# A change to a kernel

A Trainium2 kernel in raw Bass. Each change is traced through the code before it is run; then its result is given, and at the end why.

## The inputs

From the reference program:

~~~python
kernel_name = 'mk_prb_d1_jaxref_r8_0dc7c0'
_drawn_inputs = setup_inputs
def setup_inputs(seed: int=0):
    np.random.seed(seed)
    _w = jnp.asarray
    def _L0_attn_setup():
        import jax, jax.numpy as jnp
        import numpy as np
        HEADS = 16
        DIM_HEAD = 64
        RMS_EPS = 1e-12
        key = jax.random.key(seed)
        k1, k2, k3 = jax.random.split(key, 3)
        b, n, dim = (2, 256, 128)
        dim_inner = HEADS * DIM_HEAD
        x = jax.random.normal(k1, (b, n, dim), dtype=jnp.float32)
        gamma = jnp.ones((dim,), dtype=jnp.float32)
        w_qkv = jax.random.normal(k2, (dim, 3 * dim_inner), dtype=jnp.float32) * dim ** (-0.5)
        w_out = jax.random.normal(k3, (dim_inner, dim), dtype=jnp.float32) * dim_inner ** (-0.5)
        return {'x': x, 'gamma': gamma, 'w_qkv': w_qkv, 'w_out': w_out}
    _L0_attn_in = _L0_attn_setup()
    def _L0_ffn_setup():
        import jax, jax.numpy as jnp
        import numpy as np
        B, S, D, F, E = (2, 256, 128, 512, 8)
        LN_EPS = 1e-05
        def _layer_norm(x, gamma, beta):
            mu = jnp.mean(x, axis=-1, keepdims=True)
            var = jnp.mean(jnp.square(x - mu), axis=-1, keepdims=True)
            return (x - mu) * jax.lax.rsqrt(var + LN_EPS) * gamma + beta
        key = jax.random.key(seed)
        ks = jax.random.split(key, 8)
        def xavier(k, shape):
            fan_in, fan_out = (shape[-1], shape[-2])
            a = jnp.sqrt(6.0 / (fan_in + fan_out))
            return jax.random.uniform(k, shape, jnp.float32, -a, a)
        return {'tgt': jax.random.normal(ks[0], (B, S, D), jnp.float32), 'Wr': xavier(ks[1], (E, D)), 'br': jnp.zeros((E,), jnp.float32), 'W1': xavier(ks[2], (E, F, D)), 'b1': jnp.zeros((E, F), jnp.float32), 'W2': xavier(ks[3], (E, D, F)), 'b2': jnp.zeros((E, D), jnp.float32), 'gamma': jnp.ones((D,), jnp.float32), 'beta': jnp.zeros((D,), jnp.float32)}
    _L0_ffn_in = _L0_ffn_setup()
    _d = {'L0_attn_x': _L0_attn_in['x'], 'L0_attn_gamma': _L0_attn_in['gamma'], 'L0_attn_w_qkv': _L0_attn_in['w_qkv'], 'L0_attn_w_out': _L0_attn_in['w_out'], 'L0_ffn_Wr': _L0_ffn_in['Wr'], 'L0_ffn_br': _L0_ffn_in['br'], 'L0_ffn_W1': _L0_ffn_in['W1'], 'L0_ffn_b1': _L0_ffn_in['b1'], 'L0_ffn_W2': _L0_ffn_in['W2'], 'L0_ffn_b2': _L0_ffn_in['b2'], 'L0_ffn_gamma': _L0_ffn_in['gamma'], 'L0_ffn_beta': _L0_ffn_in['beta']}
    _x0 = _d['L0_attn_x']
    _d['L0_attn_x'] = jax.random.normal(jax.random.fold_in(jax.random.key(seed), 1), (4, 1024, 128), dtype=_x0.dtype)
    del _x0
    return _d
def setup_inputs(seed=0):
    import zlib
    import numpy as np
    out = dict(_drawn_inputs(seed))
    spreads = {'L0_attn_gamma': (1.0, 0.2),
     'L0_ffn_br': (0.0, 0.1),
     'L0_ffn_b1': (0.0, 0.1),
     'L0_ffn_b2': (0.0, 0.1),
     'L0_ffn_gamma': (1.0, 0.2),
     'L0_ffn_beta': (0.0, 0.1)}
    factors = {}
    for name, (base, spread) in spreads.items():
        noise = np.random.default_rng([zlib.crc32(name.encode()), seed]).standard_normal(out[name].shape)
        drawn = base * np.exp(spread * noise) if base else spread * noise
        out[name] = jnp.asarray(drawn.astype(out[name].dtype))
    for name, factor in factors.items():
        out[name] = (out[name] * factor).astype(out[name].dtype)
    return out
~~~

## The kernel

This version passes the check below. Parts that the changes do not touch are left out, as marked.

~~~python
from contextlib import ExitStack
import concourse.bass as bass
from concourse import mybir
# ... lines 4 to 9 stand in the diff
I32 = mybir.dt.int32
U32 = mybir.dt.uint32
P = 128
BANK = 512
LN_EPS = 1e-5
RMS_EPS = 1e-12
TINY = 1e-30
MASKED = -1e30
def attention_and_experts(nc, x, attn_gamma, w_qkv, w_out, w_router, b_router,
                          w1, b1, w2, b2, ffn_gamma, ffn_beta, out):
    BATCH, SEQ, D = x.shape
    EXPERTS, FF, _ = w1.shape
    HEAD = 64
    HEADS = w_out.shape[0] // HEAD
    PAIRS = HEADS // 2
    TILES = SEQ // P
    ALL_TILES = BATCH * TILES
    GROUP = BANK // P
    FT = FF // P
    SCALE = float(HEAD) ** -0.5
# ... lines 30 to 32 left out
    with ExitStack() as whole:
        def sb(ctx, name, shape, dt=F32):
            return ctx.enter_context(nc.sbuf_tensor(name, shape, dt))
        def ps(ctx, name, shape, dt=F32):
            return ctx.enter_context(nc.psum_tensor(name, shape, dt))
        def sem(name):
            return whole.enter_context(nc.semaphore(name))
# ... lines 40 to 43 left out
        ident = sb(whole, "ident", [P, P])
# ... lines 45 to 51 left out
        RT = ALL_TILES // REGIONS
        REGION = 2 * RT + EXPERTS - 1
        SORTED = REGIONS * REGION
        sorted_x = nc.dram_tensor("sorted_x", [SORTED * P, D], F32).ap()
# ... lines 56 to 87 left out
        waited = sem("waited")
# ... lines 89 to 99 left out
        def qkv_weights(sp, hp):
            src = w_qkv.rearrange("d (s h c) -> d s h c", s=3, c=P)
            sp.dma_start(w_raw[:], src[:, :, bass.ds(hp, 1)].rearrange("d s h c -> d (s h) c")
                         ).then_inc(qkv_loaded, 16)
        with ExitStack() as ph1:
            LOAD = 3
# ... lines 106 to 124 left out
            before = sb(ph1, "before", [P, EXPERTS, EXPERTS])
# ... lines 126 to 149 left out
            base = sb(ph1, "base", [P, EXPERTS])
            ends = sb(ph1, "ends", [P, EXPERTS])
            small = sb(ph1, "small", [P, EXPERTS, EXPERTS])
            slot = sb(ph1, "slot", [P, RT, EXPERTS])
# ... lines 154 to 158 left out
            rows = w2_raw[:, 0:2].rearrange("p a b -> p (a b)")[:, 0:2 * LOAD * D].rearrange(
# ... lines 160 to 163 left out
            bank = [ps(ph1, f"bank{i}", [P, BANK]) for i in range(4)]
# ... lines 165 to 212 left out
            with nc.Block() as block:
                @block.sync
                def _(sp):
                    for b in range(BATCH):
                        sp.dma_start(acc[:, b * TILES:(b + 1) * TILES],
                                     x_tiles[:, b * TILES:(b + 1) * TILES]).then_inc(x_loaded[b], 16)
                    qkv_weights(sp, 0)
                    sp.wait_ge(set_up, 1)
                    flat = sorted_x.rearrange("(p a) d -> p (a d)", p=P)
                    width = SORTED * P // 13
                    for i in range(13):
                        sp.dma_start(flat[:, i * width:(i + 1) * width], zeros[:]).then_inc(zeroed, 16)
                    src = sorted_x.rearrange("(j p) d -> p j d", p=P)
                    def load(m, slot):
                        sp.wait_ge(rows_turned, m * LOAD + 1)
                        sp.dma_start(rows[:, slot], src[:, bass.ds(m * LOAD, LOAD)]).then_inc(rows_loaded[slot], 16)
                    sp.wait_ge(turned, units.index(("w2", 1)) + 1)
                    loads = REGION // LOAD
                    for r in range(REGIONS):
                        sp.wait_ge(scattered[r], 16 * 2 * RT)
# ... lines 233 to 243 left out
                def _(pool):
# ... lines 245 to 253 left out
                    pool.affine_select(out=ident[:], in_=ident[:], pattern=[[1, P]], compare_op=ALU.is_equal,
                                       fill=0.0, base=0, channel_multiplier=-1).then_inc(set_up, 1)
                    pool.affine_select(out=earlier[:], in_=earlier[:], pattern=[[1, P]], compare_op=ALU.is_gt,
                                       fill=0.0, base=0, channel_multiplier=-1).then_inc(set_up, 1)
                    pool.affine_select(out=before[:], in_=before[:], pattern=[[1, EXPERTS], [-1, EXPERTS]],
                                       compare_op=ALU.is_gt, fill=0.0, base=0,
                                       channel_multiplier=0).then_inc(set_up, 1)
# ... lines 261 to 270 left out
                def _(act):
# ... lines 272 to 277 left out
                    half = EXPERTS * FT // 2
                    for i in range(2):
                        act.dma_start(w1_raw[:, i * half:(i + 1) * half],
                                      w1_src[:, i * half:(i + 1) * half]).then_inc(w1_loaded[i], 16)
                    act.dma_start(w2_raw[:], w2.rearrange("e d f -> d e f")).then_inc(w2_loaded, 16)
                    act.dma_start(b2_all[:], b2.partition_broadcast(P)).then_inc(b2_loaded, 16)
                    def normed(b):
                        act.wait_ge(xn_ready, b + 1)
                        if b >= 2:
                            act.wait_ge(turned, units.index(("n", (b - 1) * per_batch - 1)) + 1)
                        for t in range(TILES):
                            ins = act.activation(nrm[:, b % 2, t], xn[:, b * TILES + t], ACT.Copy,
                                                 scale=nscale[:, b * TILES + t:b * TILES + t + 1])
                        ins.then_inc(nrm_ready, 1)
                    def evacuate(u):
                        kind, n = units[u]
                        src = bank[u % 4]
                        act.wait_ge(turned, u + 1)
                        cols = slice(n * BANK, (n + 1) * BANK)
                        if kind == "w1":
                            act.activation(w1T_hi[:, n], src[:], ACT.Copy).then_inc(act_read, 1)
                        elif kind == "n":
                            act.activation(nT[:, cols], src[:], ACT.Copy, scale=agamma[:, 0:1])
                            act.activation(nT_hi[:, cols], src[:], ACT.Copy,
                                           scale=agamma[:, 0:1]).then_inc(act_read, 1)
                        elif kind == "wr":
                            act.activation(wrT[:], src[:, 0:EXPERTS], ACT.Copy).then_inc(bank_free[u % 4], 1)
                        elif kind == "xn":
                            if n >= 2:
                                act.wait_ge(logits_done, n - 1)
                            act.activation(xnT[:, n % 2], src[:], ACT.Copy).then_inc(bank_free[u % 4], 1)
                        elif kind == "w2":
                            act.activation(w2T[:, n].rearrange("p f d -> p (f d)"), src[:],
                                           ACT.Copy).then_inc(bank_free[u % 4], 1)
                        elif kind == "b1":
                            act.activation(b1T[:], src[:, 0:EXPERTS * FT], ACT.Copy).then_inc(bank_free[u % 4], 1)
# ... lines 314 to 348 left out
                    def rows_to_hi(j, k):
                        act.wait_ge(rows_turned, j + 1 + (LOAD + 1))
                        act.activation(rowsT_hi[:, k % 2], turned_rows[k % 2], ACT.Copy).then_inc(rows_hi, 1)
                    act.wait_ge(set_up, 7)
                    act.sem_inc(waited, 1)
# ... lines 354 to 357 left out
                def _(dve):
# ... lines 359 to 363 left out
                    dve.sem_inc(rows_turned, LOAD + 1)
                    dve.sem_inc(expert_copied, 4)
                    for n in range(RESULTS):
                        dve.sem_inc(expert_stored[n], 16)
# ... lines 368 to 394 left out
                    def lower(u):
                        kind, n = units[u]
                        src = bank[u % 4]
# ... lines 398 to 400 left out
                        if kind == "w1":
                            dve.tensor_tensor(w1T_lo[:, n], src[:], w1T_hi[:, n].bitcast(F32),
                                              ALU.subtract).then_inc(bank_free[u % 4], 1)
                        else:
                            cols = slice(n * BANK, (n + 1) * BANK)
                            dve.scalar_tensor_tensor(out=nT_lo[:, cols], in0=src[:], scalar=agamma[:, 0:1],
                                                     in1=nT_hi[:, cols].bitcast(F32), op0=ALU.mult,
                                                     op1=ALU.subtract).then_inc(bank_free[u % 4], 1)
                    def router(r):
                        over = [P, RT, EXPERTS]
                        shape4 = [P, RT, EXPERTS, EXPERTS]
                        dve.wait_ge(logits_done, (r + 1) * RT // GROUP)
# ... lines 413 to 428 left out
                        dve.tensor_tensor(gap[:], two[:, 1], two[:, 0], ALU.subtract).then_inc(exp_asked, 1)
# ... lines 430 to 484 left out
                    dve.sem_inc(set_up, 1)
# ... lines 486 to 488 left out
                    def rows_to_lo(j, k):
                        dve.wait_ge(rows_hi, j + 1)
                        dve.tensor_tensor(rowsT_lo[:, k % 2], turned_rows[k % 2], rowsT_hi[:, k % 2].bitcast(F32),
                                          ALU.subtract).then_inc(rows_split, 1)
                    def step(j, k, i):
# ... lines 494 to 499 left out
                        if has(j, i, 0):
                            dve.wait_ge(hidden_done, j + 1)
                            dve.tensor_copy(hidden[:, k % 2], bank[k % 2][:]).then_inc(hidden_copied, 1)
                        if has(j, i, -2):
                            dve.wait_ge(expert_stored[(k - 2) % RESULTS], times(k - 2, i, RESULTS) * 16 + 16)
                            dve.wait_ge(expert_out, j - 1)
                            dve.tensor_tensor(result[:, (k - 2) % RESULTS], obank[k % 2][:],
                                              b2_all[:, bass.ds(e, 1)].rearrange("p e d -> p (e d)"),
                                              ALU.add).then_inc(expert_copied, 1)
                    expert_steps(dve, step)
                @block.tensor
                def _(pe):
                    def turn(u):
# ... lines 513 to 515 left out
                        dst = bank[u % 4]
# ... lines 517 to 532 left out
                        else:
                            b = n // per_batch
                            pe.wait_ge(xn_ready if kind == "xn" else nrm_ready, b + 1)
                            for q in range(GROUP):
                                t = n * GROUP + q
                                src = xn[:, t] if kind == "xn" else nrm[:, b % 2, t % TILES]
# ... lines 539 to 578 left out
                    pe.sem_inc(waited, 1)
                    tile_experts = {}
                    def turn_rows(j, k, i):
                        slot = k // LOAD % 2
                        if k % LOAD == 0:
                            pe.wait_ge(rows_loaded[slot], times(k, i, 2 * LOAD) * 16 + 16)
                        pe.transpose(turned_rows[k % 2], rows[:, slot, k % LOAD], ident[:]).then_inc(rows_turned, 1)
# ... lines 586 to 618 left out
                    expert_steps(pe, step)
        wout_loaded = sem("wout_loaded")
        wqk_hi_done = sem("wqk_hi_done")
        wqk_split = sem("wqk_split")
        mask_zeroed = sem("mask_zeroed")
# ... lines 624 to 643 stand in the diff
        y_added = sem("y_added")
        stored = sem("stored")
        small2_loaded = sem("small2_loaded")
        group_taken = sem("group_taken")
        gathered = sem("gathered")
        x_again = sem("x_again")
        comb_step = sem("comb_step")
# ... lines 651 to 658 stand in the diff
            probs = sb(ph2, "probs", [P, RING, BANK])
            p_hi = sb(ph2, "p_hi", [P, RING, BANK], F32R)
            p_lo = sb(ph2, "p_lo", [P, RING, BANK], F32R)
            heads = sb(ph2, "heads", [HEAD + 1, 2, SEQ])
# ... lines 663 to 672 stand in the diff
            places = sb(ph2, "places", [P, 2 * GROUP], U32)
            two_y = sb(ph2, "two_y", [P, 2 * GROUP, D])
            x_row = sb(ph2, "x_row", [P, GROUP, D])
            gstat = sb(ph2, "gstat", [P, GROUP, 6])
            gmom = sb(ph2, "gmom", [P, GROUP, 2])
            gvar = sb(ph2, "gvar", [P, 3, GROUP])
            gsc = sb(ph2, "gsc", [P, 4, GROUP])
            max_ps = ps(ph2, "max_ps", [P, 2, BANK])
            score_ps = [ps(ph2, f"score_ps{i}", [P, BANK]) for i in range(2)]
            head_ps = ps(ph2, "head_ps", [P, SEQ])
            misc_ps = [ps(ph2, f"misc_ps{i}", [P, BANK]) for i in range(2)]
            chunks = [(half, j, max(half * BANK, j * P))
                      for half, keys in ((0, (0, 3, 1, 2)), (1, (0, 7, 1, 6, 2, 5, 4, 3))) for j in keys]
            LAST = [3, 11]
# ... lines 687 to 700 stand in the diff
            COMBINE_STEPS = 11 + RSQRT_STEPS
            Y_AT = [6, 9, 10]
            y_units = [(0, 3), (3, 3), (6, 2)]
            CUT = 11
            MISC_KINDS = ("project", "shift", "y")
            TAKEN_LATER = {"project_lo": "project", "add": "y"}
            def beside(g, c, last):
                order, at = [], g * CH + c
# ... lines 709 to 735 stand in the diff
                if (g, c) in COMBINE_AT:
                    order.append(("combine", COMBINE_AT.index((g, c)), 0))
                if g == G - 3 and c == 10 and not last:
                    order.append(("weights", 0, 0))
                if at >= LAG:
                    order.append(("pv", (at - LAG) // CH, (at - LAG) % CH))
                return order
            def numbered(order, n):
                out_, place = [], {}
                for o in order:
                    if o[0] in MISC_KINDS:
                        place[o] = n
                        out_.append((*o, n))
                        n += 1
                    elif o[0] in TAKEN_LATER:
                        out_.append((*o, place[(TAKEN_LATER[o[0]], *o[1:])]))
                    else:
                        out_.append((*o, None))
                return out_
# ... lines 755 to 762 stand in the diff
            first_units = misc_units(before_loop)
            MISC0 = len(first_units)
            def plan(last):
                order = []
                for at in range(CUT, G * CH + (LAG if last else CUT)):
                    order += beside(at // CH, at % CH, last)
                if last:
                    order += [(kind, G - 1, n) for n in range(len(y_units)) for kind in ("y", "add")]
                return numbered(order, MISC0)
# ... lines 772 to 786 stand in the diff
                return hp * (G * 2) + (g * 2 + half)
            def n_y(hp, g, n):
                return hp * (G * len(y_units)) + (g * len(y_units) + n)
            def n_batch(hp, p):
# ... lines 791 to 796 left out
            with nc.Block() as block:
                @block.sync
                def _(sp):
                    def out_weights(hp):
                        src = w_out.rearrange("(h s c) d -> c h s d", s=2, c=HEAD)
                        sp.dma_start(wo[0:HEAD, :, 0:D], src[:, bass.ds(hp, 1)].rearrange("c h s d -> c (h s) d")
                                     ).then_inc(wout_loaded, 16)
                    def copies(hp, p):
                        i = p % 2
                        sp.wait_ge(hi_done, n_batch(hp, p) * 8 + 8)
                        for s in range(2):
                            k_hi, q_hi = k_a[i][s][0:HEAD, :].bitcast(F32), q_a[i][s][0:HEAD, :].bitcast(F32)
                            sp.dma_start(k_a[i][s][HEAD:P, :].bitcast(F32), k_hi).then_inc(copies_done, 16)
# ... lines 810 to 819 stand in the diff
                                sp.wait_ge(group_taken, hp + 1)
                                sp.dma_start(x_row[:], x_tiles[:, bass.ds(hp * GROUP, GROUP)]).then_inc(x_again, 16)
                            if o[0] == "project" and o[1] == BATCH - 1 and o[2] == 5 and not last:
                                sp.wait_ge(misc_ready, n_misc(hp, o[3]) + 1)
                                qkv_weights(sp, hp + 1)
                            if o[0] == "y" and o[1:3] == (G - 1, len(y_units) - 1) and not last:
                                sp.wait_ge(misc_ready, n_misc(hp, o[3]) + 1)
                                out_weights(hp + 1)
                        if last:
                            sp.wait_ge(comb_step, PAIRS * COMBINE_STEPS)
                            for p in range(BATCH):
                                sp.wait_ge(y_added, n_y(hp, 2 * p + 1, len(y_units) - 1) + 3)
                                sp.dma_start(out_tiles[:, p * TILES:(p + 1) * TILES],
                                             acc[:, p * TILES:(p + 1) * TILES]).then_inc(stored, 16)
                            sp.wait_ge(stored, 16 * BATCH)
                    run(walk, sp)
# ... lines 836 to 857 stand in the diff
                                n = o[1] - 1
                                pool.wait_ge(group_taken, hp + 1)
                                pool.sem_inc(waited, 1)
                                pool.indirect_dma_start(
                                    two_y[:, n], None, sorted_y,
                                    bass.IndirectOffsetOnAxis(ap=places[:, n:n + 1], axis=0)).then_inc(gathered, 16)
                            if o[0] != "score":
                                continue
# ... lines 866 to 886 stand in the diff
                    act.sem_inc(probs_ready, 2)
                    act.sem_inc(heads_out[0], 1)
                    act.sem_inc(heads_out[1], 1)
                    def w_hi(hp):
                        act.wait_ge(qkv_loaded, hp * 16 + 16)
                        act.activation(wqk_hi[:], w_raw[:, 0:2], ACT.Copy).then_inc(wqk_hi_done, 1)
                    def project(hp, p, n, u):
                        i = p % 2
                        act.wait_ge(misc_ready, n_misc(hp, u) + 1)
                        src = misc_ps[u % 2]
                        if n < 4:
                            dst, cols = (q_a, k_a)[n // 2][i], slice(n % 2 * BANK, (n % 2 + 1) * BANK)
                            for s in range(2):
                                act.activation(dst[s][0:HEAD, cols], src[s * HEAD:(s + 1) * HEAD, :],
                                               ACT.Copy).then_inc(hi_done, 1)
                        else:
                            t = (n - 4) * GROUP
                            act.activation(v_hi[i][:, t:t + GROUP, :, 0:HEAD],
                                           src[:].rearrange("p (t s c) -> p t s c", s=2, c=HEAD),
# ... lines 906 to 914 stand in the diff
                            kind, g, c, u = o
                            if kind == "score":
                                half, j, q0 = chunks[c]
                                width = (half + 1) * BANK - q0
                                act.wait_ge(scores_ready, n_chunk(hp, g, c) + 1)
                                act.wait_ge(pv_done, n_chunk(hp, g, c) + 1)
                                for p in (probs, p_hi):
                                    ins = act.activation(p[:, (g * CH + c) % RING, 0:width],
                                                         score_ps[(g * CH + c) % 2][:, 0:width], ACT.Exp,
                                                         scale=SCALE)
# ... lines 925 to 931 left out
                            elif kind == "pv" and c in LAST:
                                half = LAST.index(c)
                                cols = slice(half * BANK, (half + 1) * BANK)
                                act.wait_ge(pv_done, n_chunk(hp, g, c) + 1 + RING)
                                act.activation(heads[:, g % 2, cols], head_ps[0:HEAD + 1, cols],
                                               ACT.Copy).then_inc(heads_out[half], 1)
                    run(walk, act)
                @block.vector
                def _(dve):
                    def w_lo(hp):
                        dve.wait_ge(wqk_hi_done, hp + 1)
                        dve.tensor_tensor(wqk_lo[:], w_raw[:, 0:2], wqk_hi[:].bitcast(F32),
                                          ALU.subtract).then_inc(wqk_split, 1)
                    def project(hp, p, n, u):
                        i = p % 2
                        if n >= 4:
                            t = (n - 4) * GROUP
                            dve.wait_ge(v_hi_done, n_batch(hp, p) * 2 + (n - 3))
                            dve.tensor_tensor(v_lo[i][:, t:t + GROUP],
                                              misc_ps[u % 2][:].rearrange("p (t s c) -> p t s c", s=2, c=HEAD),
                                              v_hi[i][:, t:t + GROUP, :, 0:HEAD].bitcast(F32),
                                              ALU.subtract).then_inc(v_done, 1)
                            return
                        cols = slice(n % 2 * BANK, (n % 2 + 1) * BANK)
                        src = misc_ps[u % 2]
                        for s in range(2):
                            dve.wait_ge(hi_done, n_batch(hp, p) * 8 + (n * 2 + s + 1))
                            hi = (q_a, k_a)[n // 2][i][s][0:HEAD, cols].bitcast(F32)
                            lo = q_a[i][s][HEAD:P, cols] if n < 2 else k_b[i][s][0:HEAD, cols]
# ... lines 961 to 991 stand in the diff
                            dve.wait_ge(small2_loaded, 32)
                            dve.wait_ge(x_again, hp * 16 + 16)
                            dve.tensor_copy(gsc[:, 0], mean[:, toks])
                            dve.tensor_copy(gsc[:, 1], rstd[:, toks])
# ... lines 996 to 1002 left out
                        elif part in (2, 3):
                            if part == 2:
                                dve.wait_ge(gathered, hp * (16 * 2 * GROUP) + 16 * 2 * GROUP)
# ... lines 1006 to 1012 left out
                        elif part == 5:
                            dve.sem_inc(waited, 1)
# ... lines 1015 to 1027 left out
                        else:
                            dve.tensor_tensor(x_row[:], x_row[:], fbeta[:].unsqueeze(1).broadcast_to(over),
                                              ALU.add).then_inc(comb_step, 1)
# ... lines 1031 to 1033 left out
                    def denominators(hp, g, n, u):
                        t0, tiles = y_units[n]
                        src = misc_ps[u % 2][:, 0:tiles * (D + 1)].rearrange("p (t d) -> p t d", t=tiles)
                        dve.wait_ge(misc_ready, n_misc(hp, u) + 1)
                        dve.reciprocal(rden[:, u % 2, 0:tiles], src[:, :, D]).then_inc(recip_done, 1)
                    def add_y(hp, g, n, u):
                        t0, tiles = y_units[n]
                        src = misc_ps[u % 2][:, 0:tiles * (D + 1)].rearrange("p (t d) -> p t d", t=tiles)
                        dve.wait_ge(recip_done, n_y(hp, g, n) + 1)
                        for t in range(tiles):
                            row = acc[:, g // 2 * TILES + t0 + t]
# ... lines 1045 to 1047 left out
                    dve.sem_inc(pv_done, RING)
                    dve.sem_inc(y_added, 2)
                    w_lo(0)
                    def walk(hp, order, last):
                        for o in order:
# ... lines 1053 to 1055 left out
                            elif kind == "project_lo":
                                project(hp, g, c, u)
                            elif kind == "weights":
                                w_lo(hp + 1)
                            elif kind == "y":
# ... lines 1061 to 1082 stand in the diff
                    def misc_read(hp, kind, g, n):
                        if kind == "project" and n < 4:
                            pe.wait_ge(lo_done, n_batch(hp, g) * 4 + (n + 1))
# ... lines 1086 to 1092 stand in the diff
                        if u >= 2:
                            misc_read(hp, *units[u - 2])
                        if 0 <= u - MISC0 < 2:
                            kind, g, n = misc_units(plan(False))[u - MISC0 - 2]
                            misc_read(hp, kind, g - (BATCH if kind == "project" else G), n)
                        return misc_ps[u % 2]
                    def project(hp, p, n, u):
                        toks = (p % BATCH) * SEQ
                        dst = misc_bank(hp, u)
                        if n < 4:
# ... lines 1103 to 1108 left out
                            ins = pe.matmul(dst[:], wqk_lo[:, w], nT_hi[:, cols], start=False, stop=True)
                        else:
                            for q in range(GROUP):
                                t0 = toks + ((n - 4) * GROUP + q) * P
                                ins = pe.matmul(dst[:, q * P:(q + 1) * P], nT[:, t0:t0 + P], w_raw[:, 2],
                                                start=True, stop=True)
# ... lines 1115 to 1136 stand in the diff
                        dst = score_ps[(g * CH + c) % 2][:, 0:(half + 1) * BANK - q0]
# ... lines 1138 to 1157 stand in the diff
                            pe.wait_ge(v_done, n_batch(hp, g // 2) * 2 + 2)
                        slot, cols = (g * CH + c) % RING, slice(q0, (half + 1) * BANK)
                        pe.matmul(head_ps[0:HEAD + 1, cols], v_hi[i][:, j, s], p_hi[:, slot, 0:width],
                                  start=(j == 0), stop=False)
                        pe.matmul(head_ps[0:HEAD, cols], v_lo[i][:, j, s], p_hi[:, slot, 0:width],
# ... lines 1163 to 1165 left out
                    def project_out(hp, g, n, u):
                        t0, tiles = y_units[n]
                        dst = misc_bank(hp, u)
                        if n == 0:
                            pe.wait_ge(heads_out[0], hp * G + (g + 2))
                            pe.wait_ge(heads_out[1], hp * G + (g + 2))
                            if g == 0:
                                pe.wait_ge(wout_loaded, hp * 16 + 16)
                        for t in range(tiles):
                            q0 = (t0 + t) * P
                            ins = pe.matmul(dst[:, t * (D + 1):(t + 1) * (D + 1)], heads[:, g % 2, q0:q0 + P],
                                            wo[:, g % 2], start=True, stop=True)
                        ins.then_inc(misc_ready, 1)
# ... lines 1179 to 1198 left out
def kernel(**inputs):
# ... lines 1200 to 1205 left out
    for name in _INS:
        a = _np.ascontiguousarray(inputs[name])
        arrays[f"in_{name}_dram"] = a
        args.append(nc.dram_tensor(f"in_{name}_dram", a.shape, _mybir.dt.from_np(a.dtype), kind="ExternalInput").ap())
    for i, (shape, dtype) in enumerate(_OUTS):
        dt = _mybir.dt.from_np(_np.dtype(dtype))
        args.append(nc.dram_tensor(f"out_{i}_dram", shape, dt, kind="ExternalOutput").ap())
# ... lines 1213 to 1216 left out
~~~

## The check

Each version is built for the chip and then run in the instruction-level simulator with its race detector on. The run must end, and the outputs must be finite and agree with the reference within bounds. A version can fail by a data race, a semaphore race, a deadlock, NaN or inf, wrong values, a read of memory that it has not written, or a refusal by the build. The simulator fills memory that was never written with NaN and refuses most reads of bytes that still belong to an earlier tile.

## Change 1, to the kernel above

~~~diff
--- before.py
+++ after.py
@@ -4,6 +4,7 @@
 ALU = mybir.AluOpType
 ACT = mybir.ActivationFunctionType
 AX_X = mybir.AxisListType.X
+AX_XY = mybir.AxisListType.XY
 F32 = mybir.dt.float32
 F32R = mybir.dt.float32r
 BF16 = mybir.dt.bfloat16
@@ -624,20 +625,17 @@
         attn_consts = sem("attn_consts")
         max_scores = sem("max_scores")
         max_taken = sem("max_taken")
-        max_split = sem("max_split")
-        max_step = sem("max_step")
         misc_ready = sem("misc_ready")
         hi_done = sem("hi_done")
         lo_done = sem("lo_done")
         v_hi_done = sem("v_hi_done")
         v_done = sem("v_done")
-        pool_split = sem("pool_split")
-        dve_split = sem("dve_split")
+        p_split = sem("p_split")
         copies_done = sem("copies_done")
-        shift_done = sem("shift_done")
+        shift_turned = sem("shift_turned")
+        shift_done = [sem(f"shift_done{i}") for i in range(2)]
         scores_ready = sem("scores_ready")
         probs_ready = sem("probs_ready")
-        diag_masked = sem("diag_masked")
         pv_done = sem("pv_done")
         heads_out = [sem(f"heads_out{i}") for i in range(2)]
         recip_done = sem("recip_done")
@@ -651,8 +649,8 @@
         with ExitStack() as ph2:
             q_a = [[sb(ph2, f"q_a{i}{s}", [P, SEQ], F32R) for s in range(2)] for i in range(2)]
             k_a = [[sb(ph2, f"k_a{i}{s}", [P, SEQ], F32R) for s in range(2)] for i in range(2)]
-            q_b = [[sb(ph2, f"q_b{i}{s}", [HEAD + 2, SEQ], F32R) for s in range(2)] for i in range(2)]
-            k_b = [[sb(ph2, f"k_b{i}{s}", [HEAD + 2, SEQ], F32R) for s in range(2)] for i in range(2)]
+            q_b = [[sb(ph2, f"q_b{i}{s}", [HEAD + 1, SEQ], F32R) for s in range(2)] for i in range(2)]
+            k_b = [[sb(ph2, f"k_b{i}{s}", [HEAD + 1, SEQ], F32R) for s in range(2)] for i in range(2)]
             v_hi = [sb(ph2, f"v_hi{i}", [P, TILES, 2, HEAD + 1], F32R) for i in range(2)]
             v_lo = [sb(ph2, f"v_lo{i}", [P, TILES, 2, HEAD], F32R) for i in range(2)]
             RING = 6
@@ -663,10 +661,10 @@
             wqk_hi = sb(ph2, "wqk_hi", [P, 2, P], F32R)
             wqk_lo = sb(ph2, "wqk_lo", [P, 2, P], F32R)
             wo = sb(ph2, "wo", [HEAD + 1, 2, D + 1])
-            mask = sb(ph2, "mask", [P, SEQ])
-            unread = sb(ph2, "unread", [P, 2, BANK], BF16)
+            ident16 = sb(ph2, "ident16", [P, P], BF16)
+            later = sb(ph2, "later", [P, P], BF16)
             row_max = sb(ph2, "row_max", [P, 2, TILES])
-            shift = sb(ph2, "shift", [P, 2, TILES, 2], F32R)
+            shift = sb(ph2, "shift", [GROUP, 2, P], F32R)
             rden = sb(ph2, "rden", [P, 2, 4])
             fgamma = sb(ph2, "fgamma", [P, D])
             fbeta = sb(ph2, "fbeta", [P, D])
@@ -687,14 +685,15 @@
             CH = len(chunks)
             DIAG = [q0 == j * P for _, j, q0 in chunks]
             WIDTH = [(half + 1) * BANK - q0 for half, _, q0 in chunks]
-            BY_DVE = [DIAG[c] and WIDTH[c] > 2 * P for c in range(CH)]
             LAG = 4
-            SPLIT_LAG = 2
+            CONSTS = 7
             G = BATCH * 2
-            max_parts = [(0, 0), (1, 0), (2, 0), (3, 0), (4, 0), (5, 0), (4, BANK), (6, 0), (5, BANK), (7, 0),
-                         (6, BANK), (7, BANK)]
-            MAX_AT = list(range(CH))
-            assert len(max_parts) == CH and CH % 2 == 0
+            max_parts = [(0, 0), (1, 1), (2, 0), (3, 1), (7, None), (6, None), (5, None), (4, None)]
+            MAX_AT = [0, 1, 2, 3, 4, 6, 8, 10]
+            PARTS = len(max_parts)
+            BEFORE = [-1, -1, 0, 1, 3, 4, 5, 6]
+            HALF_MAX = [3, PARTS - 1]
+            assert CH % 2 == 0
             PROJECT_AT = [{0: 0, 1: 1, 3: 2, 5: 3}, {1: 4, 5: 5}]
             GATHER_AT = [(1, c) for c in (6, 7, 8, 9, 10, 11)] + [(2, c) for c in (1, 3, 5)]
             COMBINE_AT = [(g, c) for g in (3, 4, 5) for c in (0, 2, 3, 6, 7, 10, 11)][:10 + RSQRT_STEPS]
@@ -709,27 +708,17 @@
                 final = G if last else 2 * G
                 if g < final:
                     order.append(("score", g, c))
-                if g < final and c == 1:
-                    order.append(("max_lo", g, 1))
                 if g + 1 < final and c in MAX_AT:
                     order.append(("max", g + 1, MAX_AT.index(c)))
-                if at >= SPLIT_LAG and (at - SPLIT_LAG) // CH < final:
-                    order.append(("low", (at - SPLIT_LAG) // CH, (at - SPLIT_LAG) % CH))
-                if g < final and c == 0:
-                    order.append(("max_hi", g, 1))
-                if g + 1 < final and c == 4:
-                    order.append(("max_hi", g + 1, 0))
-                if g + 1 < final and c == 5:
-                    order.append(("max_lo", g + 1, 0))
                 if c in PROJECT_AT[g % 2] and (g // 2 + 1) * 2 < final:
                     order.append(("project", g // 2 + 1, PROJECT_AT[g % 2][c]))
                     order.append(("project_lo", *order[-1][1:]))
                 if g and g < final and c in Y_AT:
                     order.append(("y", g - 1, Y_AT.index(c)))
                     order.append(("add", g - 1, Y_AT.index(c)))
-                if g + 1 < final and c == 8:
+                if g + 1 < final and c == 7:
                     order.append(("shift", g + 1, 0))
-                if g < final and c == 2:
+                if g < final and c == 1:
                     order.append(("shift", g, 1))
                 if (g, c) in GATHER_AT:
                     order.append(("gather", GATHER_AT.index((g, c)), 0))
@@ -755,8 +744,8 @@
             def misc_units(order):
                 return [o[:3] for o in order if o[0] in MISC_KINDS]
             before_loop = ([(kind, 0, n) for n in range(6) for kind in ("project", "project_lo")]
-                           + [("max", 0, m) for m in range(len(max_parts))]
-                           + [("max_hi", 0, 0), ("max_lo", 0, 0), ("shift", 0, 0)])
+                           + [("max", 0, m) for m in range(PARTS)]
+                           + [("shift", 0, 0)])
             for c in range(CUT):
                 before_loop += beside(0, c, False)
             before_loop = numbered(before_loop, 0)
@@ -772,15 +761,9 @@
             MISC = len(misc_units(plan(False)))
             assert MISC % 2 == 0
             def n_max(hp, g, m):
-                return hp * (G * len(max_parts)) + (g * len(max_parts) + m)
+                return hp * (G * PARTS) + (g * PARTS + m)
             def n_chunk(hp, g, c):
                 return hp * (G * CH) + (g * CH + c)
-            def n_diag(hp, g, c):
-                return hp * (G * sum(DIAG)) + (g * sum(DIAG) + sum(DIAG[:c]))
-            def n_dve(hp, g, c):
-                return hp * (G * sum(BY_DVE)) + (g * sum(BY_DVE) + sum(BY_DVE[:c]))
-            def n_pool(hp, g, c):
-                return hp * (G * (CH - sum(BY_DVE))) + (g * (CH - sum(BY_DVE)) + c - sum(BY_DVE[:c]))
             def n_misc(hp, u):
                 return hp * MISC + u
             def n_half(hp, g, half):
@@ -810,10 +793,17 @@
                             sp.dma_start(q_b[i][s][0:HEAD, :].bitcast(F32), q_hi).then_inc(copies_done, 16)
                     sp.dma_start(fgamma[:], ffn_gamma.partition_broadcast(P)).then_inc(small2_loaded, 16)
                     sp.dma_start(fbeta[:], ffn_beta.partition_broadcast(P)).then_inc(small2_loaded, 16)
-                    sp.wait_ge(attn_consts, 2)
+                    sp.wait_ge(attn_consts, 1)
                     out_weights(0)
+                    def lay_shift(hp, g, half):
+                        sp.wait_ge(shift_turned, n_half(hp, g, half) + 1)
+                        row = q_b[g // 2 % 2][g % 2][HEAD:HEAD + 1, half * BANK:(half + 1) * BANK]
+                        sp.dma_start(row.bitcast(F32).rearrange("o (t p) -> o t p", p=P),
+                                     shift[:, half].bitcast(F32)).then_inc(shift_done[half], 16)
                     def walk(hp, order, last):
                         for o in order:
+                            if o[0] == "shift":
+                                lay_shift(hp, o[1], o[2])
                             if o[0] == "project" and o[2] == 3:
                                 copies(hp, o[1])
                             if o[0] == "gather" and o[1] == 0:
@@ -836,22 +826,22 @@
                 @block.gpsimd
                 def _(pool):
                     pool.memset(wo[:], 0.0).then_inc(mask_zeroed, 1)
-                    pool.memset(mask[:], 0.0).then_inc(mask_zeroed, 1)
                     for i in range(2):
                         pool.memset(v_hi[i][:, :, :, HEAD:HEAD + 1].bitcast(F32), 1.0).then_inc(mask_zeroed, 1)
+                    pool.memset(later[:], 0.0).then_inc(mask_zeroed, 1)
                     pool.wait_ge(mask_zeroed, 4)
-                    tri = mask[:, SEQ - P:SEQ]
-                    pool.affine_select(out=tri, in_=tri, pattern=[[-1, P]], compare_op=ALU.is_ge, fill=MASKED,
-                                       base=0, channel_multiplier=1).then_inc(attn_consts, 1)
-                    pool.wait_ge(attn_consts, 1)
                     pool.memset(wo[HEAD:HEAD + 1, :, D:D + 1], 1.0).then_inc(attn_consts, 1)
-                    n = 2
+                    n = 1
                     for i in range(2):
                         for s in range(2):
                             pool.wait_ge(attn_consts, n)
-                            pool.memset(k_b[i][s][HEAD:HEAD + 2, :].bitcast(F32), 1.0).then_inc(attn_consts, 1)
+                            pool.memset(k_b[i][s][HEAD:HEAD + 1, :].bitcast(F32), 1.0).then_inc(attn_consts, 1)
                             n += 1
                     pool.wait_ge(attn_consts, n)
+                    pool.tensor_copy(ident16[:], ident[:]).then_inc(attn_consts, 1)
+                    pool.affine_select(out=later[:], in_=later[:], pattern=[[1, P]], compare_op=ALU.is_ge,
+                                       fill=MASKED, base=0, channel_multiplier=-1).then_inc(attn_consts, 1)
+                    pool.wait_ge(attn_consts, CONSTS)
                     def walk(hp, order, last):
                         for o in order:
                             if o[0] == "gather" and o[1]:
@@ -866,21 +856,10 @@
                             _, g, c, _ = o
                             slot = (g * CH + c) % RING
                             pool.wait_ge(probs_ready, n_chunk(hp, g, c) + 1 + 2)
-                            if DIAG[c]:
-                                pool.sem_inc(waited, 1)
-                                for tile in (probs[:, slot, 0:P], p_hi[:, slot, 0:P].bitcast(F32)):
-                                    out_tile = p_hi[:, slot, 0:P] if tile.tensor.name == "p_hi" else tile
-                                    ins = pool.affine_select(out=out_tile, in_=tile, pattern=[[1, P]],
-                                                             compare_op=ALU.is_ge, fill=0.0, base=0,
-                                                             channel_multiplier=-1)
-                                ins.then_inc(diag_masked, 1)
-                            if not BY_DVE[c]:
-                                if DIAG[c]:
-                                    pool.wait_ge(diag_masked, n_diag(hp, g, c) + 1)
-                                w = WIDTH[c]
-                                pool.tensor_tensor(p_lo[:, slot, 0:w], probs[:, slot, 0:w],
-                                                   p_hi[:, slot, 0:w].bitcast(F32),
-                                                   ALU.subtract).then_inc(pool_split, 1)
+                            w = WIDTH[c]
+                            pool.tensor_tensor(p_lo[:, slot, 0:w], probs[:, slot, 0:w],
+                                               p_hi[:, slot, 0:w].bitcast(F32),
+                                               ALU.subtract).then_inc(p_split, 1)
                     run(walk, pool)
                 @block.scalar
                 def _(act):
@@ -906,9 +885,8 @@
                                            ACT.Copy).then_inc(v_hi_done, 1)
                     def shifts(hp, g, half, u):
                         act.wait_ge(misc_ready, n_misc(hp, u) + 1)
-                        dst = q_b[g // 2 % 2][g % 2]
-                        act.activation(dst[HEAD:HEAD + 2, half * BANK:(half + 1) * BANK], misc_ps[u % 2][0:2, :],
-                                       ACT.Copy).then_inc(shift_done, 1)
+                        act.activation(shift[:, half], misc_ps[u % 2][0:GROUP, 0:P], ACT.Copy,
+                                       scale=-1.0).then_inc(shift_turned, 1)
                     w_hi(0)
                     def walk(hp, order, last):
                         for o in order:
@@ -961,31 +939,13 @@
                             ins = dve.tensor_tensor(lo, src[s * HEAD:(s + 1) * HEAD, :], hi, ALU.subtract)
                         ins.then_inc(lo_done, 1)
                     def maximum(hp, g, m):
-                        t, k0 = max_parts[m]
-                        width = min((t + 1) * P - k0, BANK)
-                        end = SEQ if (t + 1) * P <= k0 + BANK else SEQ - P
-                        if g == 0 and m == 0:
-                            dve.wait_ge(attn_consts, 1)
+                        t, bank = max_parts[m]
                         dve.wait_ge(max_scores, n_max(hp, g, m) + 1)
-                        if g or m >= 2:
-                            dve.wait_ge(max_taken, n_max(hp, g, m) - 1)
-                        dve.sem_inc(waited, 1)
-                        so_far = row_max[:, g % 2, t:t + 1]
-                        dve.tensor_tensor_reduce(out=unread[:, m % 2, 0:width], in0=max_ps[:, m % 2, 0:width],
-                                                 in1=mask[:, end - width:end], scale=1.0,
-                                                 scalar=so_far if k0 else MASKED, op0=ALU.add, op1=ALU.max,
-                                                 accum_out=so_far).then_inc(max_taken, 1)
-                    def max_hi(hp, g, half):
-                        rows = slice(half * GROUP, (half + 1) * GROUP)
-                        dve.wait_ge(max_taken, n_max(hp, g, max_parts.index((3, 0) if half == 0 else (7, BANK))) + 1)
-                        dve.tensor_scalar(shift[:, g % 2, rows, 0], row_max[:, g % 2, rows], -1.0, None,
-                                          ALU.mult).then_inc(max_step, 1)
-                    def max_lo(hp, g, half):
-                        rows = slice(half * GROUP, (half + 1) * GROUP)
-                        dve.wait_ge(max_step, n_half(hp, g, half) + 1)
-                        dve.scalar_tensor_tensor(out=shift[:, g % 2, rows, 1], in0=row_max[:, g % 2, rows],
-                                                 scalar=-1.0, in1=shift[:, g % 2, rows, 0].bitcast(F32),
-                                                 op0=ALU.mult, op1=ALU.subtract).then_inc(max_split, 1)
+                        if bank is None:
+                            src, axes = max_ps[:, :, 0:(t + 1) * P // 2], AX_XY
+                        else:
+                            src, axes = max_ps[:, bank, 0:(t + 1) * P], AX_X
+                        dve.tensor_reduce(row_max[:, g % 2, t:t + 1], src, axes, ALU.max).then_inc(max_taken, 1)
                     def combine(hp, part):
                         toks, over = bass.ds(hp * GROUP, GROUP), [P, GROUP, D]
                         if part == 0:
@@ -1061,22 +1021,11 @@
                                 denominators(hp, g, c, u)
                             elif kind == "add":
                                 add_y(hp, g, c, u)
-                            elif kind == "max_hi":
-                                max_hi(hp, g, c)
-                            elif kind == "max_lo":
-                                max_lo(hp, g, c)
                             elif kind == "gather" and g == 0:
                                 dve.tensor_copy(places[:].rearrange("p (n q) -> p n q", n=2),
                                                 slots[:, :, bass.ds(hp * GROUP, GROUP)]).then_inc(group_taken, 1)
                             elif kind == "combine":
                                 combine(hp, g)
-                            elif kind == "low" and BY_DVE[c]:
-                                half, j, q0 = chunks[c]
-                                slot, width = (g * CH + c) % RING, (half + 1) * BANK - q0
-                                dve.wait_ge(diag_masked, n_diag(hp, g, c) + 1)
-                                dve.tensor_tensor(p_lo[:, slot, 0:width], probs[:, slot, 0:width],
-                                                  p_hi[:, slot, 0:width].bitcast(F32),
-                                                  ALU.subtract).then_inc(dve_split, 1)
                     run(walk, dve)
                 @block.tensor
                 def _(pe):
@@ -1086,7 +1035,7 @@
                         elif kind == "project":
                             pe.wait_ge(v_done, n_batch(hp, g) * 2 + (n - 3))
                         elif kind == "shift":
-                            pe.wait_ge(shift_done, n_half(hp, g, n) + 1)
+                            pe.wait_ge(shift_turned, n_half(hp, g, n) + 1)
                         else:
                             pe.wait_ge(y_added, n_y(hp, g, n) + 3)
                     def misc_bank(hp, u):
@@ -1115,22 +1064,29 @@
                         ins.then_inc(misc_ready, 1)
                     def max_scores_of(hp, g, m):
                         i, s = g // 2 % 2, g % 2
-                        t, k0 = max_parts[m]
-                        k1 = min((t + 1) * P, k0 + BANK)
+                        t, bank = max_parts[m]
                         if m == 0 and s == 0:
                             pe.wait_ge(copies_done, n_batch(hp, g // 2) * 64 + 64)
                             pe.wait_ge(lo_done, n_batch(hp, g // 2) * 4 + 4)
-                        if g or m >= 2:
-                            pe.wait_ge(max_taken, n_max(hp, g, m) - 1)
-                        pe.matmul(max_ps[:, m % 2, 0:k1 - k0], q_a[i][s][:, t * P:(t + 1) * P],
-                                  k_a[i][s][:, k0:k1], start=True, stop=True).then_inc(max_scores, 1)
+                        if g or BEFORE[m] >= 0:
+                            pe.wait_ge(max_taken, n_max(hp, g, BEFORE[m]) + 1)
+                        elif m == 0:
+                            pe.wait_ge(max_taken, n_max(hp, 0, 0))
+                        rows = q_a[i][s][:, t * P:(t + 1) * P]
+                        for b in (0, 1) if bank is None else (bank,):
+                            w = (t + 1) * P // 2 if bank is None else (t + 1) * P
+                            k0 = b * w if bank is None else 0
+                            last = bank is not None or b == 1
+                            ins = pe.matmul(max_ps[:, b, 0:w], rows, k_a[i][s][:, k0:k0 + w],
+                                            start=True, stop=not last)
+                            if last:
+                                ins = pe.matmul(max_ps[:, b, w - P:w], later[:], ident16[:], start=False, stop=True)
+                        ins.then_inc(max_scores, 1)
                     def shifts(hp, g, half, u):
                         dst = misc_bank(hp, u)
-                        pe.wait_ge(max_split, n_half(hp, g, half) + 1)
-                        for q in range(GROUP):
-                            ins = pe.transpose(dst[0:2, q * P:(q + 1) * P],
-                                               shift[:, g % 2, half * GROUP + q, :].bitcast(F32), ident[:])
-                        ins.then_inc(misc_ready, 1)
+                        pe.wait_ge(max_taken, n_max(hp, g, HALF_MAX[half]) + 1)
+                        pe.transpose(dst[0:GROUP, 0:P], row_max[:, g % 2, half * GROUP:(half + 1) * GROUP],
+                                     ident[:]).then_inc(misc_ready, 1)
                     def score(hp, g, c):
                         half, j, q0 = chunks[c]
                         i, s = g // 2 % 2, g % 2
@@ -1138,20 +1094,19 @@
                         keys, qs = slice(j * P, (j + 1) * P), slice(q0, (half + 1) * BANK)
                         pe.wait_ge(probs_ready, n_chunk(hp, g, c) + 1)
                         if g == 0 and c == 0:
-                            pe.wait_ge(attn_consts, 6)
+                            pe.wait_ge(attn_consts, CONSTS)
                         if j == 0:
-                            pe.wait_ge(shift_done, n_half(hp, g, half) + 1)
+                            pe.wait_ge(shift_done[half], hp * (16 * G) + (16 * g + 16))
                         pe.matmul(dst, k_a[i][s][:, keys], q_a[i][s][:, qs], start=True, stop=False)
-                        pe.matmul(dst, k_b[i][s][:, keys], q_b[i][s][:, qs], start=False,
-                                  stop=True).then_inc(scores_ready, 1)
+                        ins = pe.matmul(dst, k_b[i][s][:, keys], q_b[i][s][:, qs], start=False, stop=not DIAG[c])
+                        if DIAG[c]:
+                            ins = pe.matmul(dst[:, 0:P], ident16[:], later[:], start=False, stop=True)
+                        ins.then_inc(scores_ready, 1)
                     def values(hp, g, c):
                         half, j, q0 = chunks[c]
                         i, s = g // 2 % 2, g % 2
                         width = (half + 1) * BANK - q0
-                        if BY_DVE[c]:
-                            pe.wait_ge(dve_split, n_dve(hp, g, c) + 1)
-                        else:
-                            pe.wait_ge(pool_split, n_pool(hp, g, c) + 1)
+                        pe.wait_ge(p_split, n_chunk(hp, g, c) + 1)
                         if j == 0:
                             pe.wait_ge(heads_out[half], hp * G + (g + 1))
                         if c == 0:
~~~

### Trace

1. The hunks, in order.
 - `AX_XY` is added.
 - Semaphores: `max_split`, `max_step`, `pool_split`, `dve_split` and `diag_masked` go. `p_split`, `shift_turned` and a two-element `shift_done` come.
 - Buffers: `q_b` and `k_b` shrink to 65 rows. `mask` and `unread` go. `ident16` and `later` ([128,128] bf16) come. `shift` becomes [4,2,128].
 - Schedule: `max_parts` has 8 entries, and `MAX_AT`, `BEFORE`, `HALF_MAX` and `CONSTS = 7` are set. `beside` drops `max_hi`, `max_lo` and `low`, and puts shifts at c=7 and c=1.
 - SP gains `lay_shift`. Pool builds `later` and `ident16` and does every `p_lo`.
 - Act's `shifts` writes `shift`. DVE's `maximum` becomes `tensor_reduce`.
 - PE adds mask matmuls in `max_scores_of` and `score`, and one transpose per half.

2. Mask values. `affine_select` on `later` keeps 0 where f-p >= 0 and fills -1e30 elsewhere. In `score`, `ident16.T @ later` gives later[key, query], masked for query < key. In `max_scores_of`, `later.T @ ident16` gives later[key, query] at out[query, key], which is the same rule. For t=3 in bank 1, w=512 and the mask lands on columns 384:512, the diagonal. For t=7, w=512 per bank; for t=4, w=320, keys 320:640, with the mask on local 192:320, keys 512:640. The arithmetic is right.

3. Do the masks accumulate properly? Each bank gets `start=True` over 0:w, then `start=False` on a subset whose bits are set. By the Trainium skill's PSUM page, a matmul without first_mm adds where the bit is set. The widest output is 512 fp32, one bank. This closes.

4. `max_ps` reuse. Parts 0,1,2,3 use banks 0,1,0,1, and BEFORE for 2 and 3 names parts 0 and 1. Part 4 uses both banks and waits for part 3, which the DVE takes after part 2. Parts 5, 6 and 7 wait for 4, 5 and 6. At g=1, m=0 and m=1 wait for n_max(0,1,-1)+1 = 8, every part of g=0. At hp=0, g=0, m=0 waits for 0. No bank is written while it is read.

5. `row_max` and `shift` reuse. max(g+2) is run during g+1, and its `max_scores` increments come from PE matmuls after the transpose of shift(g,1) at c=1. The next Act write of `shift[:, 0]` follows a PE transpose at c=7. That transpose comes after score(g,0) waited `shift_done[0]` for 16g+16, so the DMA has finished reading. For half 1 the wait is at c=4 and the rewrite at the next c=1. Each `shift_done` entry has one DMA in flight. Closed.

6. Does the DMA row collide with an old read of `q_b`? g=4 reuses the row of g=0. Its transpose is issued at g=3, after all g=0 scores, and the write follows it through `misc_ready` and `shift_turned`. Closed by that chain.

7. Misc units. There are 24 projects, 16 shifts and 24 y, so 64, which is even. `before_loop` has 6 projects, 1 shift, 4 projects and 2 shifts, so 13. The last two of a plan are y at c=9 and c=10. With g-G they ask for `y_added` >= 1 and 2 at hp=0, met by the initial `sem_inc` of 2. A shift's bank is read by Act alone, and `shift_turned` covers that read.

8. Deadlock over SP? Walking `before_loop`, SP issues `copies` at project 3 and later waits `shift_turned` 1. That needs the transpose, max part 3 and `copies_done` 64, all issued earlier. At c=7, shift(g+1,0) needs part 3, placed at c=3. Shift(g,1) needs part 7, placed at c=10 of the preceding g. No cycle appears.

9. `p_lo` split. Pool waits `probs_ready` n+3 against an initial 2, subtracts and increments `p_split`; `values` waits n_chunk+1. Act overwrites the ring slot after `pv_done` of the chunk six back, which follows its `p_split`. Closed.

10. Constant counts. `mask_zeroed` gets wo, v_hi twice and `later`, so 4. `attn_consts` gets 1 for wo, 4 for `k_b`, 1 for `ident16` and 1 for the select, so 7. SP's wait for 1 covers wo, since Pool waits between these. The totals match `CONSTS`.

11. Who orders the first read of `later` and `ident16`? The only printed PE wait is in `score`: `if g == 0 and c == 0: pe.wait_ge(attn_consts, CONSTS)`. But `before_loop` puts `("max", 0, m)` for m=0..7 ahead of `beside(0, 0, ...)`. So `pe.matmul(max_ps[:, b, w - P:w], later[:], ident16[:], ...)` is issued eight times before that wait. Its own waits at m=0 are `copies_done` 64, `lo_done` 4 and `max_taken` 0.

12. Does one of those imply `attn_consts` 7? `copies_done` comes from SP after `sp.wait_ge(attn_consts, 1)`, which orders only the wo memset and what Pool did before it. The select and the copy are increments 6 and 7, after four `k_b` memsets. `lo_done` comes from DVE after Act's `hi_done`; the printed Act prologue and `w_hi` wait on `qkv_loaded`, never on the constants. The old DVE wait `attn_consts` 1 is removed, and the new `maximum` waits only for `max_scores`. PE's closing lines are left out, but they are unchanged, and the old count ended at 6, so no useful wait for 7 stands there.

13. What is seen? Pool's select rewrites `later` and its copy writes `ident16`, while PE reads both with no path of waits. Projections and copy DMAs probably give Pool time to finish, so the bytes would likely be initialised, but that is timing and not order. The Trainium skill's overview states the engines run in parallel and synchronise only through semaphores.

14. Remaining doubt: `lay_shift` pairs a [1,4,128] destination with a [4,128] source. Element counts agree at 512, partition use is legal, and the builder's shape rule is not printed.

15. Weighing: the DMA shape is an open builder question. The unordered read of `later` and `ident16` by the first max matmuls follows from printed lines on every schedule. A report of a data race between Pool's writes and PE's reads is forecast; stale or NaN contents would need Pool to be much slower.

Verdict before the run: it fails with a data race (chance of passing: 12 in 100).

### Result

The version failed with a data race.

~~~text
RaceCondition: Single-core race (core 0)
READ(ident16) without proper synchronization with prior op WRITE(ident16) which is Pool instruction #91, but this READ is only synchronized with Pool instructions through #86.
Prior Instruction I-3072 :  PL TensorCopy wait:S[attn_consts]>=5 out=[dt.bfloat16@ident16_set:[[128, 128], [1, 128]]] in=[dt.float32@ident_set:[[128, 128], [1, 128]]]  update:S[attn_consts]++1
Current Instruction I-6294 :  PE Matmult out=[dt.float32@max_ps_set:[[1024, 128], [1, 128]]] in=[dt.bfloat16@ident16_set:[[128, 128], [1, 128]], dt.bfloat16@later_set:[[128, 128], [1, 128]]] start_tensor_calc=False stop_tensor_calc=True tile_size=(128, 128) tile_position=(0, 0)  update:S[max_scores]++1
~~~

## Trying a fix

Steps 11 and 12 found this fault. The message's Pool TensorCopy, instruction #91, writes `ident16`, while PE matmul I-6294 reads it synchronized only through Pool #86. `max_scores_of` must wait for `attn_consts` to reach `CONSTS`, which also covers `later`; the wait in `score` comes too late.

~~~diff
--- before.py
+++ after.py
@@ -1073,4 +1073,5 @@
                         elif m == 0:
                             pe.wait_ge(max_taken, n_max(hp, 0, 0))
+                            pe.wait_ge(attn_consts, CONSTS)
                         rows = q_a[i][s][:, t * P:(t + 1) * P]
                         for b in (0, 1) if bank is None else (bank,):
~~~

The branch runs at g=0, m=0, before PE's first read of either constant, and later maxima follow it in PE order. The seven increments depend on no PE matmul of this phase in the printed lines, so the wait should not deadlock. No buffer or count changes. The remaining risk is a second fault that this one hid, above all the unequal shapes in `lay_shift`; the build reached the race detector, so that shape was at least accepted. Chance of passing: 82 in 100.

The patched version passed the check.

The run confirms that the wait for `CONSTS` ahead of the first mask matmul suffices in the simulator; the patched version was not run on a chip. It is a cure: both constants are complete before PE first reads them. It gives up the overlap of the first unmasked maximum matmul with Pool's set-up. The wait could stand directly before the mask matmul instead, and the one in `score` is now redundant.

## Why change 1 failed

The deciding rule, from the Trainium skill's overview, is that engines run in parallel and synchronise only through semaphores. Before the change the early maxima read `mask` on DVE, behind `dve.wait_ge(attn_consts, 1)`, and the change removed that wait with the mask. A chip could read an unwritten identity or an unmasked `later` and get a wrong `row_max`. How often is not run.

The trace in hindsight. The forecast was right. Steps 11 and 12 decided it, by the order of `before_loop` and the single increment of `attn_consts` that `copies_done` implies. Step 6 is false for half 1: "Its transpose is issued at g=3" holds for half 0 only, as half 1 of g=4 is placed at c=1 of g=4. Its chain still follows the g=0 scores. Step 3 is too wide in "Each bank gets": in parts 4 to 7 bank 0 gets only its `start=True` matmul, and the `start=False` mask goes to bank 1 alone, which leaves its conclusion standing. Step 12 names the select before the copy, but the copy is increment 6 and the select is increment 7. Step 12 rested on left-out PE lines, and the message confirms that they hold no useful wait. Step 13's timing ("probably give Pool time") was a guess. Step 14's shape doubt is settled for build and simulator, because the patched version keeps `lay_shift` unchanged and passes.

To carry over. When a constant moves into a new earlier use on another engine, find that engine's first read in the unrolled schedule, and check that its waits reach the last increment of the constant's set-up, not just the first.
